# A change to a kernel

A Trainium2 kernel in raw Bass. Each change is traced through the code before it is run; then its result is given, and at the end why.

## The inputs

From the reference program:

~~~python
kernel_name = 'mk_gnn_ffn_d2_gnn_r8_c04f3a'
~~~

The reference program's inputs, by name, type and shape:

~~~text
x: float32 [1250, 768]
src: int32 [20000]
dst: int32 [20000]
L0_gnn_W0: float32 [768, 768]
L0_gnn_al0: float32 [12, 64]
L0_gnn_ar0: float32 [12, 64]
L0_gnn_b0: float32 [768]
L0_gnn_W1: float32 [768, 768]
L0_gnn_al1: float32 [12, 64]
L0_gnn_ar1: float32 [12, 64]
L0_gnn_b1: float32 [768]
L0_gnn_W2: float32 [768, 768]
L0_gnn_al2: float32 [1, 768]
L0_gnn_ar2: float32 [1, 768]
L0_gnn_b2: float32 [768]
L0_ffn_router_w: float32 [8, 768]
L0_ffn_w1: float32 [8, 256, 768]
L0_ffn_w2: float32 [8, 768, 256]
L1_gnn_W1: float32 [768, 2048]
L1_gnn_a1_src: float32 [4, 512]
L1_gnn_a1_dst: float32 [4, 512]
L1_gnn_b1: float32 [2048]
L1_gnn_W2: float32 [2048, 768]
L1_gnn_a2_src: float32 [1, 768]
L1_gnn_a2_dst: float32 [1, 768]
L1_gnn_b2: float32 [768]
L1_ffn_Wg: float32 [768, 8]
L1_ffn_W1: float32 [8, 768, 384]
L1_ffn_b1: float32 [8, 384]
L1_ffn_W2: float32 [8, 384, 768]
L1_ffn_b2: float32 [8, 768]
~~~

## The kernel

This version passes the check below. Parts that the changes do not touch are left out, as marked.

~~~python
from contextlib import ExitStack
import numpy as np
import concourse.bass as bass
from concourse import mybir
F32 = mybir.dt.float32
BF16 = mybir.dt.bfloat16
I16 = mybir.dt.int16
I32 = mybir.dt.int32
ALU = mybir.AluOpType
ACT = mybir.ActivationFunctionType
AX = mybir.AxisListType
N = 1250
P = 125
T = N // P
HALF = N // 2
HT = T // 2
E = 20000
EP = 125
PER = 4
GROUPS = E // (PER * EP)
C = 768
CK = C // 128
# ... lines 23 to 31 left out
SLOPE = 0.2
ST = 128
# ... lines 34 to 46 left out
STREAM, STREAM_TO = 3, 7
BEHIND = 4
KEEP_AT, BACK_AT, FINISH_AT_BLOCK, REUSE_AT = 4, 7, 6, 11
TURN_BANK, BACK_BANK = 7, 6
# ... lines 51 to 70 left out
class Step:
    def __init__(self, eng, sem):
        self.eng, self.sem, self.base, self.k = eng, sem, 0, 0
    def add(self, instruction):
        instruction.then_inc(self.sem, 1)
        self.k += 1
    def wait(self):
        self.eng.wait_ge(self.sem, self.base + self.k)
    def enter(self, i, per_round):
        self.kept = self.base + self.k
        self.base, self.k, self.per = self.kept + i * per_round, 0, per_round
    def leave(self, rounds):
        assert self.k == self.per, (self.k, self.per)
        self.base, self.k = self.kept + rounds * self.per, 0
class Gat:
    def __init__(self, name, heads, width, k_tiles, prep, spill, add_z, signals, before):
        self.inner = before if before is not None and before.batched else None
        self.name, self.H, self.D, self.KT = name, heads, width, k_tiles
        self.F = heads * width
        self.K = k_tiles * 128
# ... lines 91 to 106 stand in the diff
        laid = heads - own
        of_rest = [n - (u == 0) for u, n in enumerate(of)]
        of_dma = of_rest if own else of
        told = 0 if heads == 1 else 1
        self.totals = dict(
            w_in=[48, 64] if spill else [16] * 2, v_in=self.vectors, scored=T, x_in=[16 * HT * (not spill and self.inner is None)] * 2, x_free=T, half_prep=T, mid=T, prepped=T, tp_ready=G * T, xt_ready=G * T,
            zp_ready=NC * T, z_ready=NC * T, ones=1, spilled=[16 * HT * spill] * 2, elt_ready=3 * told, elt_sb=3 * told, scaled=1, el_out=16 * told,
            elb_in=[16 * n for n in of_rest], r_ready=heads, rt_ready=laid, rt_sb=laid, r_out=[16 * n for n in of_dma],
# ... lines 115 to 120 stand in the diff
        self.since = {k: [0, 0] if isinstance(v, list) else 0 for k, v in self.totals.items()}
        if before is not None:
# ... lines 123 to 130 left out
        self.w_in = signals["w_in"]
        self.v_in = signals["v_in"]
        self.scored = signals["scored"]
        self.scaled = signals["scaled"]
        self.relued = signals["relued"]
# ... lines 136 to 141 stand in the diff
        self.r2_in = signals["r2_in"]
        self.x_in = signals["x_in"]
# ... lines 144 to 147 left out
        self.tp_ready = signals["tp_ready"]
# ... lines 149 to 151 left out
        self.ones = signals["ones"]
# ... lines 153 to 170 left out
class Moe:
    def __init__(self, name, inner, balanced, bias, sem, yg_in, yg_free, before):
        self.name, self.I, self.IC, self.balanced, self.bias = name, inner, inner // 128, balanced, bias
# ... lines 174 to 179 left out
        self.tp_ready = s("tp_ready")
# ... lines 181 to 197 left out
        self.w_in = s("w_in", 2)
# ... lines 199 to 204 left out
        self.loads = 48 if bias else 32
        self.yg_in, self.yg_free, self.before = yg_in, yg_free, before
        self.y_done = s("y_done")
        self.stored = s("stored")
def graph_transformer(nc, A, out):
    ctx = ExitStack()
    with ctx:
        sems = []
        def sem(name):
            s = ctx.enter_context(nc.semaphore(name))
            sems.append(s)
            return s
        def sb(name, shape, dt=F32):
# ... lines 218 to 222 left out
        elr = sb("elr", [P, T * 24])
# ... lines 224 to 230 left out
        def carve(at, parts, width):
            assert at + width <= ARENA, (at, width)
            return arena[0:parts, at:at + width]
        P_AT, P_W = 0, 12500
        Z_AT, Z_W = P_AT + P_W, 10260
# ... lines 236 to 246 left out
        banks = [psum[:, i * 512:(i + 1) * 512] for i in range(8)]
        def dram(name, shape, dt=F32):
# ... lines 249 to 258 left out
        signals = dict(
            w_in=[sem("w_in0"), sem("w_in1")],
            v_in=sem("v_in"),
# ... lines 262 to 267 left out
            scored=sem("scored"),
            relued=sem("relued"),
# ... lines 270 to 275 stand in the diff
            r2_in=[sem("r2_in0"), sem("r2_in1")],
            x_in=[sem("x_in0"), sem("x_in1")],
# ... lines 278 to 281 left out
            tp_ready=sem("tp_ready"),
# ... lines 283 to 285 left out
            ones=sem("ones"),
# ... lines 287 to 305 left out
        layers = []
# ... lines 307 to 316 left out
        for n, L in enumerate(layers):
            L.W, L.al, L.ar = [(A["L0_gnn_W0"], A["L0_gnn_al0"], A["L0_gnn_ar0"]),
                               (A["L0_gnn_W1"], A["L0_gnn_al1"], A["L0_gnn_ar1"]),
                               (A["L0_gnn_W2"], A["L0_gnn_al2"], A["L0_gnn_ar2"]),
                               (A["L1_gnn_W1"], A["L1_gnn_a1_src"], A["L1_gnn_a1_dst"]),
                               (A["L1_gnn_W2"], A["L1_gnn_a2_src"], A["L1_gnn_a2_dst"])][n]
# ... lines 323 to 329 stand in the diff
                at = YG_AT + YG * C
            else:
# ... lines 332 to 350 left out
            if L.batched:
# ... lines 352 to 357 left out
                at += 4 * HALF
                L.rb2 = [carve(at + u * N, P, N) for u in range(2)]
# ... lines 360 to 366 stand in the diff
                L.row = [L.rb[0][:, r, :] for r in range(2)]
                L.e = [carve(at + u * HALF, P, HALF) for u in range(2)]
                at += 2 * HALF
                L.m = [carve(at + u * HALF, P, HALF) for u in range(2)]
                at += 2 * HALF
            if L.H > 1:
                L.junk = carve(at, P, HALF).bitcast(BF16)
                at += HALF
                width = HT * 64 if L.batched else L.D
# ... lines 376 to 491 left out
        tab = carve(at + 120, 1, 4 * T).bitcast(I32)
# ... lines 493 to 510 left out
        MAX_STEPS = [0, 1, 3, 4, 6, 7, 9, 10, 12, 13]
        ROWS_AT = 15
# ... lines 513 to 518 stand in the diff
            e.nop(nofuse=True)
        def graph_sync(e):
            e.dma_start(ident[:, :], A["ident"]).then_inc(gs["in"], 16)
            e.dma_start(iota, over(A["nodes"])).then_inc(gs["in"], 16)
            e.dma_start(lim, A["group_limits"]).then_inc(gs["in"], 16)
            e.dma_start(spread[:, :], A["spread"]).then_inc(gs["in"], 16)
            for j, name in enumerate(("dst", "src")):
# ... lines 526 to 536 stand in the diff
        def load_residual(e, L, M):
            e.wait_ge(L.r_ready, L.since["r_ready"] + 1)
            e.dma_start(M.wr, M.router.rearrange("(k p) e -> p k e", p=128)).then_inc(M.c_in, 16)
            e.dma_start(M.rbias, over(M.raw_bias)).then_inc(M.c_in, 16)
            e.dma_start(M.lanes, over(A["lanes"])).then_inc(M.c_in, 16)
            e.dma_start(M.order, over(A["order"])).then_inc(M.c_in, 16)
            e.dma_start(M.steps, over(A["steps"])).then_inc(M.c_in, 16)
            e.dma_start(M.node, A["node_ids"]).then_inc(M.c_in, 16)
            e.dma_start(M.lower, A["before"]).then_inc(M.c_in, 16)
            if M.bias:
                e.dma_start(M.b1, A["L1_b1"]).then_inc(M.c_in, 16)
            with e.Fori(0, HT) as i:
                for u in range(2):
# ... lines 550 to 555 stand in the diff
                    e.wait_ge(L.tp_ready, L.since["tp_ready"] + len(L.groups) * (t - 1))
                e.dma_start(L.xin[t % 2], by_tile(L.src)[:, t, :]).then_inc(L.x_in[t % 2], 16)
# ... lines 558 to 563 stand in the diff
                with e.Fori(1 if L.late else 0, HT) as i:
                    for u in range(2):
                        t = 2 * i + u
                        e.wait_ge(L.x_free, L.since["x_free"] + t + 1)
                        e.dma_start(L.xin[u], by_tile(L.src)[:, t, :]).then_inc(L.x_in[u], 16)
# ... lines 569 to 606 left out
            def load_z(h, u):
                e.dma_start(L.zh[u][:, :, 0:L.D], by_tile(z_heads[h, :, :])).then_inc(L.z_in[u], 16)
# ... lines 609 to 625 left out
            if L.spill:
                for u in range(2):
                    e.wait_ge(L.spilled[u], L.since["spilled"][u] + 16 * HT)
                e.wait_ge(L.ones, L.since["ones"] + 1)
# ... lines 630 to 649 left out
        def moe_sync(e, M, following):
# ... lines 651 to 656 left out
            def load_piece(k, lo, hi):
                rows = slice(k * 128, (k + 1) * 128)
                e.dma_start(following.w_sb[:, k, lo:hi], following.W[rows, lo:hi]).then_inc(following.w_in[k // 3], 16)
# ... lines 660 to 714 left out
        def begin_late(e, L, following):
# ... lines 716 to 718 left out
            for u in range(2):
                e.wait_ge(L.stored[u], L.since["stored"][u] + 16 * (HT * (L.H - 2) + 1))
                e.dma_start(following.xin[u][:, 0:done], by_tile(following.src)[:, u, 0:done]).then_inc(following.x_in[u], 16)
            e.wait_ge(L.p_ready, L.since["p_ready"] + 4 + 2 * T * L.H)
            e.dma_start(following.xbias, over(following.src_bias)).then_inc(following.v_in, 16)
        def gat_to_gat(e, L, following):
# ... lines 725 to 734 left out
            if following.inner is None:
                previous_stored(e, L)
            gat_sync(e, following)
# ... lines 738 to 746 stand in the diff
            p_is_free(e, layers[2])
            moe_sync(e, moes[0], layers[3])
            gat_sync(e, layers[3])
# ... lines 750 to 752 left out
        def gat_gpsimd(e, L):
            def store(h):
                for half in range(2):
                    for d in range(HT):
# ... lines 757 to 760 left out
                        e.dma_start(by_tile(L.dst)[:, j, bass.ds(h * L.D, L.D)],
                                    L.og[j % 2][:, 0:L.D]).then_inc(L.stored[j % 2], 16)
# ... lines 763 to 766 left out
        def moe_gpsimd(e, M):
            e.wait_ge(y_clear, 16 * (MAX_TILES - MIN_TILES))
            e.wait_ge(M.c_in, 128 if M.bias else 112)
# ... lines 770 to 773 left out
            e.tensor_copy(M.rows, M.list[:, 0:1]).then_inc(M.rows_ready, 1)
# ... lines 775 to 777 left out
            with e.Fori(0, n) as g:
                e.wait_ge(M.xg_in, 16 * g + 16)
                apart(e)
                e.tensor_copy(M.rows, M.list[:, bass.ds(g + 1, 1)]).then_inc(M.rows_ready, 1)
# ... lines 782 to 801 left out
        def _(e):
            e.sem_inc(gs["oh"], PER * GROUPS)
            e.sem_inc(gs["used"], PER * GROUPS + PER)
            L = layers[0]
# ... lines 806 to 812 stand in the diff
            for M in moes:
                e.sem_inc(M.xt_ready, 3)
                for u in range(2):
                    e.sem_inc(M.xn_out[u], 16)
                e.sem_inc(M.y_sb, 1)
                e.sem_inc(M.h_sb, 1)
                e.sem_inc(M.y_out, 16)
# ... lines 820 to 825 left out
        def graph_begin(e):
# ... lines 827 to 834 left out
            e.transpose(banks[7][0:2 * T, 0:GROUPS], rng, ident[0:GROUPS, 0:GROUPS]).then_inc(gs["ranges_t"], 1)
            e.wait_ge(gs["ranges"], 2)
# ... lines 837 to 848 stand in the diff
                e.wait_ge(gs["blk_sb"], b)
            for c, (_, w) in enumerate(cuts):
# ... lines 851 to 879 left out
        def gat_tensor(e, L):
            G, NC = len(L.groups), len(L.chunks)
            def transposes(t, u):
                e.wait_ge(L.prepped, L.since["prepped"] + t + 1)
                for g, (k0, n) in enumerate(L.groups):
# ... lines 885 to 888 left out
                    ins.then_inc(L.tp_ready, 1)
            def project(t, u, chunks=range(NC)):
                e.wait_ge(L.xt_ready, L.since["xt_ready"] + 2 + G * (t + 1))
                for c in chunks:
                    at, w = L.chunks[c]
                    bank = banks[2 + (u * NC + c) % L.ring]
                    e.wait_ge(L.z_ready, L.since["z_ready"] + RING - L.ring + NC * t + c + 1)
                    for k in range(L.KT):
                        ins = e.matmul(bank[0:P, 0:w], L.xt[u][:, k, :], L.w_sb[:, k, at:at + w],
                                       start=(k == 0), stop=(k == L.KT - 1))
                        if c == 0 and k == 0:
                            ins.then_inc(L.x_free, 1)
# ... lines 901 to 910 stand in the diff
                        graph_block(e, b, *told)
                    if b >= 1:
                        e.wait_ge(gs["at_sb"], 3 * b)
                        transposes(b - 1, (b - 1) % 2)
# ... lines 915 to 920 stand in the diff
                        graph_turn(e, b, 0)
                    if b + 1 < T:
                        told = graph_span(e, b + 1)
# ... lines 924 to 935 left out
            def project_first():
# ... lines 937 to 939 left out
                for part in range(2):
                    if part == 1:
                        e.wait_ge(L.w_in[1], L.since["w_in"][1] + 16)
# ... lines 943 to 950 left out
            def both(t, u, last):
                if not (last and u == 1):
                    transposes(t + 1, 1 - u)
                if L.late and isinstance(t, int) and t == 0:
                    project_first()
                else:
                    project(t, u)
            def spread_el(tiles):
                for t in tiles:
                    e.wait_ge(L.scored, L.since["scored"] + 2 + t + 1)
                    ins = e.matmul(banks[5 + t // 4][0:P, (t % 4) * P:(t % 4 + 1) * P], L.elr[:, t, 0:1].to_broadcast([P, P]),
                                   ident[0:P, 0:P], start=True, stop=True)
                ins.then_inc(L.el_spread, 1)
# ... lines 964 to 977 left out
            if L.late:
                for u in range(2):
                    both(u, u, False)
# ... lines 981 to 991 stand in the diff
                both(T - 1, 1, True)
                spread_el(range(8, T))
            for g in range(3 if L.H > 1 else 0):
                if g == 0:
                    e.wait_ge(L.scored, L.since["scored"] + 2 + T)
# ... lines 997 to 1002 left out
            def turn_r(h, u):
# ... lines 1004 to 1007 left out
                bank = banks[3 if isinstance(h, int) and h == 0 else TURN_BANK if L.batched else 0]
                e.transpose(bank[0:2 * T, 0:P], small[0:P, 64 + u * 2 * T:64 + (u + 1) * 2 * T], ident[0:P, 0:P]).then_inc(L.rt_ready, 1)
# ... lines 1010 to 1077 left out
            def batched_head(h, u, first, last):
                for j in range(2 * T):
# ... lines 1080 to 1097 left out
                        turn_r(h + 1, 1 - u)
                    if j >= BEHIND:
# ... lines 1100 to 1105 stand in the diff
            spread_r(1)
            if L.batched:
# ... lines 1108 to 1128 left out
        def turn_nodes(e, M, t):
            if t == 0:
                e.wait_ge(M.c_in, 128 if M.bias else 112)
            e.wait_ge(M.prepped, t + 1)
            for g in range(2):
# ... lines 1134 to 1137 left out
                ins.then_inc(M.tp_ready, 1)
            if t > 0:
                route_nodes(e, M, t - 1)
        def moe_tensor(e, M):
# ... lines 1142 to 1161 left out
            def expert(x, u, i):
                e.wait_ge(M.w_in[u], M.loads * (i + 1))
# ... lines 1164 to 1186 left out
        def _(e):
# ... lines 1188 to 1190 left out
            for n in range(3, 5):
                gat_tensor(e, layers[n])
            moe_tensor(e, moes[1])
# ... lines 1194 to 1199 stand in the diff
                e.wait_ge(gs["bias"], b - 1)
            for c, (at, w) in enumerate(cuts):
                ins = e.activation(a_blk[b % 2][:, at:at + w], banks[4 + c][0:P, 0:w], ACT.Copy)
            ins.then_inc(gs["blk_sb"], 1)
        def keep_turned(e, b, g):
            e.wait_ge(gs["at_ready"], 3 * b + g + 1)
            n = min(4, T - 4 * g)
            e.activation(AT[:, 4 * g:4 * g + n, b * P:(b + 1) * P],
                         banks[TURN_BANKS[g]][0:P, 0:n * P].rearrange("p (s d) -> p s d", s=n),
                         ACT.Copy).then_inc(gs["at_sb"], 1)
# ... lines 1210 to 1215 stand in the diff
            def mid(t, u):
                e.wait_ge(L.half_prep, L.since["half_prep"] + t + 1)
                if L.prep == "ln":
# ... lines 1219 to 1221 left out
            def turned(t, u):
                for g, (k0, n) in enumerate(L.groups):
                    e.wait_ge(L.tp_ready, L.since["tp_ready"] + G * t + g + 1)
                    e.activation(L.xt[u][:, k0:k0 + n, :], banks[g % 2][:, 0:n * P].rearrange("p (k n) -> p k n", k=n),
                                 ACT.Copy).then_inc(L.xt_ready, 1)
# ... lines 1227 to 1232 stand in the diff
                        e.wait_ge(L.scored, L.since["scored"] + t + 1)
                    if L.spill and c == 1 and isinstance(i, int) and i == 0:
# ... lines 1235 to 1240 left out
                    if L.batched:
                        o = L.z[:, t, at // 64:(at + w) // 64, 0:64]
                        s = bank[0:P, 0:w].rearrange("p (h f) -> p h f", f=64)
                    elif L.spill:
# ... lines 1245 to 1250 stand in the diff
                    e.wait_ge(L.z_ready, L.since["z_ready"] + RING + NC * (t + 1))
                    e.dma_start(z_heads[1:L.H, :, :].rearrange("h (t p) f -> p t h f", p=P)[:, t, :, :],
# ... lines 1253 to 1258 stand in the diff
                        mid(b, b % 2)
                    if b >= 1:
# ... lines 1261 to 1266 left out
                        keep(b - 2, b % 2, None, [1])
                    if b < T:
# ... lines 1269 to 1274 stand in the diff
                turned(0, 0)
            def around(i):
# ... lines 1277 to 1293 left out
            for g in range(3 if L.H > 1 else 0):
                n = min(4, T - 4 * g)
# ... lines 1296 to 1301 stand in the diff
                for u in range(2):
                    e.wait_ge(L.spilled[u], L.since["spilled"][u] + 16 * HT)
            def copy_row1(half):
# ... lines 1305 to 1307 left out
                e.activation(L.row[0][:, at + 4 * P:at + HALF], banks[4 + 2 * half][0:P, 0:P], ACT.Copy).then_inc(L.row1_sb, 1)
# ... lines 1309 to 1316 left out
            def rows(h, u):
                e.wait_ge(L.rt_ready, L.since["rt_ready"] + h + L.batched)
                bank = banks[3 if isinstance(h, int) and h == 0 else TURN_BANK if L.batched else 0]
                e.activation(L.rt[u], bank[0:2 * T, 0:P], ACT.Copy).then_inc(L.rt_sb, 1)
            def exps(h, u, i, js):
                for j in js:
# ... lines 1323 to 1326 left out
                    e.activation(L.e[j % 2], L.m[j % 2], ACT.Exp, bias=L.el2[:, s, bass.ds(h, 1)]).then_inc(L.e_ready, 1)
            def relu(h, u, i, j):
# ... lines 1329 to 1334 left out
                e.activation(L.r2[half][0:P, s % 3, :], L.erb[u][:, half * HALF:(half + 1) * HALF], ACT.Relu,
                             bias=L.el8[:, s, bass.ds(h, 1)], scale=1.0 - SLOPE).then_inc(L.relued, 1)
            def exponentials(h, j):
                half, s = j // T, j % T
                if vector_block(h, j):
                    e.wait_ge(L.added, L.since["added"] + heads_before(h, ADDS, ADDS + MORE) + moved_before(h) + of_vector(h, j) + 1)
                    src = L.ex[j % 4]
                else:
                    e.wait_ge(L.t_ready, L.since["t_ready"] + heads_before(h, TURNS, TURNS - MORE) - moved_before(h) + j - of_vector(h, j) + 1)
                    src = block_exponents(j)
                e.wait_ge(L.p_ready, L.since["p_ready"] + 2 * T * h + j + 1)
                apart(e)
                e.activation(L.ex[j % 4], src, ACT.Exp, bias=L.el2[:, s, bass.ds(h, 1)]).then_inc(L.e_ready, 1)
# ... lines 1348 to 1393 left out
        def moe_scalar(e, M):
# ... lines 1395 to 1419 left out
            def expert(x):
                lo, hi = span(e, M, x)
                with e.Fori(lo, hi) as g:
# ... lines 1423 to 1428 left out
                    for ci in range(M.IC):
                        src = banks[6][:, ci * ST:(ci + 1) * ST]
# ... lines 1431 to 1450 left out
        def graph_begin_vector(e, st):
# ... lines 1452 to 1486 left out
            e.tensor_copy(tab, tab_f).then_inc(gs["ranges"], 1)
# ... lines 1488 to 1499 left out
        def graph_bias(e, b):
            e.wait_ge(gs["blk_sb"], b + 1)
            e.tensor_scalar(MB[:, b, :], a_blk[b % 2], 0.0, NONE, ALU.is_equal, ALU.mult).then_inc(gs["bias"], 1)
        def add_loops(e):
            for t in range(T):
                e.tensor_tensor(AT[:, t, t * P:(t + 1) * P], AT[:, t, t * P:(t + 1) * P], ident[0:P, 0:P], ALU.add)
                e.tensor_tensor(MB[:, t, t * P:(t + 1) * P], MB[:, t, t * P:(t + 1) * P], noti[:, :], ALU.mult).then_inc(gs["loops"], 1)
# ... lines 1507 to 1516 left out
        def norm_b(e, st, o, x, u, root, root_at, done):
# ... lines 1518 to 1521 left out
            e.tensor_scalar(o, x, small[0:P, 24 + 2 * u:25 + 2 * u], inv, ALU.subtract, ALU.mult).then_inc(done, 1)
# ... lines 1523 to 1532 left out
        def gat_vector(e, st, L):
            if L is layers[0]:
                graph_begin_vector(e, st)
            elif not L.late:
                e.wait_ge(L.v_in, L.since["v_in"] + L.vectors)
            if L.batched or L.inner is None and not L.spill:
                e.memset(L.z_ones, 1.0).then_inc(L.ones, 1)
            def prep(t, u, i):
                if L.spill:
                    x = moes[0].acc[:, t, :]
                    add_outputs(e, moes[0], t)
                    e.wait_ge(moes[0].y_done, t + 1)
                    norm_a(e, st, x, u, L.half_prep)
                    e.wait_ge(L.x_free, L.since["x_free"] + t + 1)
                    norm_b(e, st, L.xin[u], x, u, L.mid, L.since["mid"] + t + 1, L.prepped)
                    return
                x = L.xin[u]
                if L.inner is not None:
                    e.wait_ge(L.x_free, L.since["x_free"] + t + 1)
                    by_head = lambda a: a.rearrange("p (h d) -> p h d", d=64)
                    st.add(e.tensor_tensor(by_head(x), L.inner.z[:, t, :, 0:64], by_head(L.xbias), ALU.add))
                    st.wait()
                    e.tensor_scalar(L.low[u], x, 0.0, None, ALU.min).then_inc(L.half_prep, 1)
                    e.wait_ge(L.mid, L.since["mid"] + t + 1)
                    e.scalar_tensor_tensor(out=x, in0=L.low[u], scalar=-1.0, in1=x, op0=ALU.add, op1=ALU.max).then_inc(L.prepped, 1)
                    return
                if L.prep == "ln":
                    e.wait_ge(L.x_in[u], L.since["x_in"][u] + 16 * (i + 1))
                    norm_a(e, st, x, u, L.half_prep)
                    norm_b(e, st, x, x, u, L.mid, L.since["mid"] + t + 1, L.prepped)
# ... lines 1563 to 1615 stand in the diff
                prep(1, 1, 0)
# ... lines 1617 to 1630 stand in the diff
            v = [small[0:P, 44:44 + T], small[0:P, 54:54 + T]]
            part = [small[0:P, 128:128 + T], small[0:P, 138:138 + T], mx]
            max_junk = L.junk if L.batched else L.sjunk
            def max_part(g, tiles):
                e.wait_ge(L.el_spread, L.since["el_spread"] + g + 1)
                n = min(4, T - 4 * g) * P
                for t in tiles:
                    st.wait()
# ... lines 1639 to 1650 stand in the diff
            def max_tile(h, u, i, t):
# ... lines 1652 to 1656 left out
            def max_end(h, u):
# ... lines 1658 to 1667 left out
                e.scalar_tensor_tensor(out=r[:, T:2 * T], in0=er, scalar=SLOPE, in1=v[1], op0=ALU.mult, op1=ALU.subtract).then_inc(L.r_ready, 1)
# ... lines 1669 to 1686 left out
            def copy_row2(half):
# ... lines 1688 to 1692 left out
                e.tensor_copy(L.row[1][:, at + 4 * P:at + HALF], banks[5 + 2 * half][0:P, 0:P]).then_inc(L.row2_sb, 1)
# ... lines 1694 to 1704 left out
            def weights(h, j):
# ... lines 1706 to 1712 left out
                if L.batched:
                    e.scalar_tensor_tensor(out=Ph[half][:, s, :], in0=L.ex[j % 4], scalar=2.0, in1=counts,
                                           op0=ALU.min, op1=ALU.mult).then_inc(L.p_ready, 1)
                    return
                e.scalar_tensor_tensor(out=Ph[half][:, s, :], in0=L.e[j % 2], scalar=2.0,
                                       in1=counts, op0=ALU.min, op1=ALU.mult).then_inc(L.p_ready, 1)
            rds = [small[0:P, 110 + half * HT:110 + (half + 1) * HT] for half in range(2)]
            def finish(h, half, tiles=range(HT)):
                rd = rds[half if L.batched else 0]
                if L.batched:
# ... lines 1723 to 1729 left out
                    e.tensor_tensor(o, sums[:, :, 0:64], rd.rearrange("p (t o) -> p t o", o=1).to_broadcast([P, HT, 64]),
                                    ALU.mult).then_inc(L.out_done, 1)
# ... lines 1732 to 1734 left out
                    for part in range(2):
                        zh = L.z[:, part * HT:(part + 1) * HT, h, 0:64]
                        st.add(e.tensor_tensor(zh, L.og[part][:, 0:HT * 64].rearrange("p (t f) -> p t f", t=HT), zh, ALU.add))
                    return
                for d in tiles:
                    j = half * HT + d
                    e.wait_ge(L.ag_ready, L.since["ag_ready"] + T * h + j + 1)
                    bank = 2 + 2 * (j if isinstance(h, int) and h == 0 and j < STREAM else j % 2)
# ... lines 1743 to 1748 left out
                    late = L.spill and isinstance(h, int) and h == L.H - 1
# ... lines 1750 to 1752 left out
                    for c, (at, w) in enumerate(L.cols):
                        w -= c
                        src = banks[bank + c][0:P, 0:w]
# ... lines 1756 to 1890 left out
            following = layers[4]
# ... lines 1892 to 1909 left out
        def moe_vector(e, st, M):
# ... lines 1911 to 1979 left out
            if M.balanced:
# ... lines 1981 to 1989 left out
                e.tensor_tensor(g[6], g[0], wide(col[1]), ALU.mult).then_inc(M.gates, 1)
            else:
                e.tensor_tensor(g[6], g[7], g[1], ALU.mult).then_inc(M.gates, 1)
# ... lines 1993 to 2006 left out
            def copy_outputs(g, u):
# ... lines 2008 to 2010 left out
                for c in range(2):
                    o, src = M.y[:, c * (C // 2):(c + 1) * (C // 2)], banks[2 + c][:, 0:C // 2]
# ... lines 2013 to 2042 left out
def kernel(**inputs):
    import concourse.bacc as bacc
    from concourse.bass_utils import run_bass_kernel_spmd as run
    a = {n: np.ascontiguousarray(inputs[n]) for n in _KEEP}
    a["L0_router"] = np.ascontiguousarray(np.asarray(inputs["L0_ffn_router_w"]).T)
# ... lines 2048 to 2053 stand in the diff
    a["order"] = np.arange(EX, 0, -1).astype(np.float32)
    a["lanes"] = np.arange(ST).astype(np.float32)
    a["no_outputs"] = np.zeros((ST, C), np.float32)
# ... lines 2057 to 2066 left out
~~~

## The check

Each version is built for the chip and then run in the instruction-level simulator with its race detector on. The run must end, and the outputs must be finite and agree with the reference within bounds. A version can fail by a data race, a semaphore race, a deadlock, NaN or inf, wrong values, a read of memory that it has not written, or a refusal by the build. The simulator fills memory that was never written with NaN and refuses most reads of bytes that still belong to an earlier tile.

## Change 1, to the kernel above

~~~diff
--- before.py
+++ after.py
@@ -91,16 +91,18 @@
         self.prep, self.spill, self.add_z = prep, spill, add_z
         self.batched = width == 64
         self.late = k_tiles == 16
+        self.told = not spill and not self.late
+        self.extra = 2 * heads if self.told else 0
         self.groups = [(g, min(4, k_tiles - g)) for g in range(0, k_tiles, 4)]
         if spill:
             self.chunks = [(h * width, width) for h in range(heads)]
             self.ring = 2
         else:
-            self.chunks = [(0, self.F // 2), (self.F // 2, self.F // 2)]
+            self.chunks = [(0, self.F // 2), (self.F // 2, self.F // 2 + self.extra)]
             self.ring = 2
         self.cols = [(0, width + 1)] if self.batched else [(0, width // 2), (width // 2, width // 2 + 1)]
         bias = prep == "elu"
-        self.vectors = 48 if bias else 32
+        self.vectors = 16 * bias + 32 * (not self.told)
         G, NC, of = len(self.groups), len(self.chunks), [(heads + 1) // 2, heads // 2]
         banks = 2 * heads if self.batched else T * heads
         own = not self.batched
@@ -115,6 +117,7 @@
             el_spread=3, r_first=1, r_spread=2, row1_sb=2, row2_sb=2,
             rb_in=[16 * n * own for n in of_dma], relued=(2 * T * heads - len(FIRST_LEAN)) * self.batched, t_ready=(TURNS * heads - MORE - moved_before(heads)) * self.batched,
             added=(ADDS * heads + MORE + moved_before(heads)) * self.batched, rb2_in=[16 * n * self.batched for n in of_rest],
+            wt_in=32 * self.told, wa_ready=self.told, wa_kept=self.told and self.inner is not None, wa_in=self.told,
             sums_sb=2 * heads * self.batched, back=2 * heads * self.batched,
             er_in=[16 * n * self.batched for n in of], r2_in=[48 * heads * self.batched] * 2, z_in=[16 * n * spill for n in of_dma], e_ready=2 * T * heads, leaned=2 * T * heads * (not self.batched),
             p_ready=2 * T * heads, p_free=2 * heads * (not self.batched), ag_ready=banks, out_done=banks, stored=[(8 * banks - 16) * (heads > 1 and not self.batched)] * 2)
@@ -136,6 +139,10 @@
         self.t_ready = signals["t_ready"]
         self.added = signals["added"]
         self.sums_sb = signals["sums_sb"]
+        self.wt_in = signals["wt_in"]
+        self.wa_ready = signals["wa_ready"]
+        self.wa_kept = signals["wa_kept"]
+        self.wa_in = signals["wa_in"]
         self.back = signals["back"]
         self.rb2_in = signals["rb2_in"]
         self.er_in = signals["er_in"]
@@ -270,6 +277,10 @@
             t_ready=sem("t_ready"),
             added=sem("added"),
             sums_sb=sem("sums_sb"),
+            wt_in=sem("wt_in"),
+            wa_ready=sem("wa_ready"),
+            wa_kept=sem("wa_kept"),
+            wa_in=sem("wa_in"),
             back=sem("back"),
             rb2_in=[sem("rb2_in0"), sem("rb2_in1")],
             er_in=[sem("er_in0"), sem("er_in1")],
@@ -323,7 +334,12 @@
             L.src = [A["x"], None, None, None, raw3][n]
             L.src_bias = [None, A["L0_gnn_b0"], A["L0_gnn_b1"], None, A["L1_gnn_b1"]][n]
             L.dst = raw3
-            L.w_sb = carve(P_AT, 128, L.KT * L.F).rearrange("p (k f) -> p k f", k=L.KT)
+            L.w_sb = carve(P_AT, 128, L.KT * (L.F + L.extra)).rearrange("p (k f) -> p k f", k=L.KT)
+            if L.told:
+                L.wt = carve(P_AT + CK * (C + 24), 128, CK * C).rearrange("p (f k) -> p f k", f=CK)
+                L.spots = carve(Z_AT + 9060, 128, CK * L.extra).rearrange("p (f e) -> p f e", f=CK)
+                L.wa = carve(Z_AT + 9210, 128, CK * L.extra).rearrange("p (k e) -> p k e", k=CK)
+                L.turned_w, L.turned_a = A["L0_wt" + L.name[1]], A["L0_spots" + L.name[1]]
             at = S_AT
             if L.spill:
                 L.xin = [carve(XN_AT + u * L.K, P, L.K) for u in range(2)]
@@ -360,7 +376,7 @@
                 at += 2 * N
                 L.row = [carve(Z_AT + T * 12 * 65, P, N), L.rb2[0]]
                 L.sums = carve(Z_AT + T * 12 * 65, 65, HALF)
-                L.last_sums = [carve(P_AT + CK * C + half * HALF, 65, HALF) for half in range(2)]
+                L.last_sums = [carve(P_AT + CK * (C + 24) + half * HALF, 65, HALF) for half in range(2)]
             else:
                 L.rb = [carve(at + u * 2 * N, P, 2 * N).rearrange("p (r d) -> p r d", r=2) for u in range(min(2, L.H))]
                 at += 2 * N * min(2, L.H)
@@ -513,6 +529,7 @@
         TURN_BANKS = (7, 0, 1)
         TURN_EARLY, ROWS_EARLY = 7, 8
         TURN_FIRST, ROWS_FIRST = 13, 14
+        EARLY_MAXES = [0, 2, 4, 7, T]
         FIRST_MAXES = [0, 0] + [1] * 16 + [2, 2]
         NODES_AT = {3: [0], 4: [1], 5: [2, 3], 6: [4, 5], 7: [6], 8: [7], 9: [8]}
         def apart(e):
@@ -526,11 +543,11 @@
                 e.dma_start(e_nat[j], A[name].rearrange("(j e) -> j e", j=GROUPS)).then_inc(gs["in"], 16)
         def load_projection(e, L, part):
             rows = slice(part * L.KT // 2, (part + 1) * L.KT // 2)
-            e.dma_start(L.w_sb[:, rows, :], L.W.rearrange("(k p) f -> p k f", p=128)[:, rows, :]).then_inc(L.w_in[part], 16)
+            e.dma_start(L.w_sb[:, rows, 0:L.F], L.W.rearrange("(k p) f -> p k f", p=128)[:, rows, :]).then_inc(L.w_in[part], 16)
         def load_vectors(e, L):
             if L.late:
                 e.wait_ge(L.v_in, L.since["v_in"] + 16)
-            for u, r in enumerate((L.al, L.ar)):
+            for u, r in enumerate(() if L.told else (L.al, L.ar)):
                 e.dma_start(L.al_b[u].rearrange("p h d -> p (h d)"), over(r.rearrange("h d -> (h d)"))).then_inc(L.v_in, 16)
             if L.src_bias is not None and not L.late:
                 e.dma_start(L.xbias, over(L.src_bias)).then_inc(L.v_in, 16)
@@ -550,6 +567,9 @@
                     t = 2 * i + u
                     e.wait_ge(L.out_done, L.since["out_done"] + t + 1)
                     e.dma_start(M.rawt[u], by_tile(M.res)[:, t, :]).then_inc(M.x_in[u], 16)
+        def load_turned(e, L):
+            e.dma_start(L.spots, L.turned_a.rearrange("(f p) e -> p f e", p=128)).then_inc(L.wt_in, 16)
+            e.dma_start(L.wt, L.turned_w.rearrange("(f p) k -> p f k", p=128)).then_inc(L.wt_in, 16)
         def load_first_tiles(e, L, tiles):
             for t in tiles:
                 if t >= 2:
@@ -558,6 +578,9 @@
         def gat_sync(e, L):
             if not L.spill:
                 load_vectors(e, L)
+            if L is layers[1]:
+                e.wait_ge(L.tp_ready, L.since["tp_ready"] + len(L.groups))
+                load_turned(e, layers[2])
             if L is layers[0]:
                 load_first_tiles(e, L, range(2, T))
             elif not L.spill and L.inner is None:
@@ -738,9 +761,12 @@
         @block.sync
         def _(e):
             graph_sync(e)
+            load_turned(e, layers[0])
             load_first_tiles(e, layers[0], range(2))
             for part in range(2):
                 load_projection(e, layers[0], part)
+            e.wait_ge(layers[0].wa_ready, 1)
+            load_turned(e, layers[1])
             gat_sync(e, layers[0])
             gat_to_gat(e, layers[0], layers[1])
             gat_to_gat(e, layers[1], layers[2])
@@ -806,7 +832,6 @@
             e.sem_inc(L.x_free, 2)
             e.sem_inc(L.p_free, 2)
             e.sem_inc(L.p_ready, 4)
-            e.sem_inc(L.scored, 2)
             e.sem_inc(L.out_done, 2)
             with e.Fori(MIN_TILES, MAX_TILES) as g:
                 e.dma_start(y_rows.rearrange("(g p) f -> p g f", p=ST)[:, g, :], A["no_outputs"]).then_inc(y_clear, 16)
@@ -837,12 +862,17 @@
             e.transpose(banks[6][0:1, 0:2 * T], red, ident[0:2 * T, 0:2 * T]).then_inc(gs["ranges_t"], 1)
             e.wait_ge(gs["ranges"], 3)
             e.wait_ge(gs["zero"], 1)
+        def weigh(e, L, bank):
+            e.wait_ge(L.wt_in, L.since["wt_in"] + 32)
+            for k in range(CK):
+                for f in range(CK):
+                    ins = e.matmul(bank[:, k * L.extra:(k + 1) * L.extra], L.wt[:, f, k * 128:(k + 1) * 128], L.spots[:, f, :],
+                                   start=(f == 0), stop=(f == CK - 1))
+            ins.then_inc(L.wa_ready, 1)
         def graph_span(e, b):
-            return [load() for load in graph_bounds(e, b)]
-        def graph_bounds(e, b):
-            return (lambda: e.value_load(tab[0:1, b:b + 1], min_val=0, max_val=GROUPS - 1),
-                    lambda: e.value_load(tab[0:1, T + b:T + b + 1], min_val=1, max_val=GROUPS),
-                    lambda: e.value_load(tab[0:1, 2 * T + b:2 * T + b + 1], min_val=0, max_val=T * GROUPS))
+            return (e.value_load(tab[0:1, b:b + 1], min_val=0, max_val=GROUPS - 1),
+                    e.value_load(tab[0:1, T + b:T + b + 1], min_val=1, max_val=GROUPS),
+                    e.value_load(tab[0:1, 2 * T + b:2 * T + b + 1], min_val=0, max_val=T * GROUPS))
         def graph_block(e, b, lo, hi, before):
             acc = [banks[4 + c][0:P, 0:w] for c, (_, w) in enumerate(cuts)]
             if b >= 1:
@@ -901,10 +931,13 @@
                     ins.then_inc(L.zp_ready, 1)
             if L is not layers[0]:
                 transposes(0, 0)
+            if L.told and L is not layers[0]:
+                e.wait_ge(L.wa_in, L.since["wa_in"] + 1)
             for c in range(0 if L is layers[0] else 1 if L.late else 2):
                 e.wait_ge(L.w_in[c], L.since["w_in"][c] + L.totals["w_in"][c])
             def project_with_graph():
                 graph_begin(e)
+                weigh(e, L, banks[3])
                 told = graph_span(e, 0)
                 for b in range(T + 1):
                     if b < T:
@@ -915,6 +948,7 @@
                     if b == 2:
                         for c in range(2):
                             e.wait_ge(L.w_in[c], L.since["w_in"][c] + L.totals["w_in"][c])
+                        e.wait_ge(L.wa_in, 1)
                     if b >= 2:
                         project(b - 2, b % 2, [0])
                     if b < T:
@@ -981,11 +1015,13 @@
             if L is layers[0]:
                 project_with_graph()
             else:
-                with e.Fori(1 if L.late else 0, HT - 2) as i:
+                with e.Fori(1 if L.late else 0, HT - 3) as i:
                     for u in range(2):
                         both(2 * i + u, u, False)
+                both(T - 6, 0, False)
+                spread_el(range(0, 4))
+                both(T - 5, 1, False)
                 both(T - 4, 0, False)
-                spread_el(range(0, 4))
                 both(T - 3, 1, False)
                 both(T - 2, 0, True)
                 spread_el(range(4, 8))
@@ -1100,6 +1136,10 @@
                         sum_block(h, (j - BEHIND) // T, (j - BEHIND) % T)
                     elif not first:
                         sum_block(h - 1, 1, T + j - BEHIND)
+            following = layers[layers.index(L) + 1] if L.batched else None
+            if following is not None:
+                weigh(e, following, banks[4])
+                e.wait_ge(following.wa_kept, following.since["wa_kept"] + 1)
             spread_r(0)
             if L.batched:
                 turn_r(0, 0)
@@ -1194,6 +1234,10 @@
         def graph_begin_scalar(e):
             e.wait_ge(gs["et_ready"], 1)
             e.activation(e_t.rearrange("p w a j -> p (w a j)"), banks[7][0:EP, 0:2 * PER * GROUPS], ACT.Copy).then_inc(gs["et_sb"], 1)
+        def keep_weighed(e, L, bank, o):
+            e.wait_ge(L.wa_ready, L.since["wa_ready"] + 1)
+            src = bank[:, 0:CK * L.extra].rearrange("p (k e) -> p k e", k=CK)
+            return e.activation(o, src, ACT.Copy)
         def keep_block(e, b):
             e.wait_ge(gs["blk_ready"], b + 1)
             if b >= 2:
@@ -1210,6 +1254,7 @@
         def gat_scalar(e, L):
             G, NC = len(L.groups), len(L.chunks)
             if L is layers[0]:
+                e.sem_inc(L.scored, 2)
                 e.sem_inc(L.xt_ready, 2)
                 e.sem_inc(L.z_ready, RING)
                 e.sem_inc(L.e_ready, 2)
@@ -1227,6 +1272,7 @@
             def keep(t, u, i, chunks=range(NC)):
                 for c in chunks:
                     at, w = L.chunks[c]
+                    w -= L.extra * (c == 1)
                     bank = banks[2 + (u * NC + c) % L.ring]
                     e.wait_ge(L.zp_ready, L.since["zp_ready"] + NC * t + c + 1)
                     if L.spill and c == 1:
@@ -1245,6 +1291,8 @@
                         o, s = L.stage[u][:, c - 1, :] if c else L.zh[0][:, t, 0:w], bank[0:P, 0:w]
                     else:
                         o, s = L.z[:, t, at:at + w], bank[0:P, 0:w]
+                    if L.told and c == 1:
+                        e.activation(L.elr[:, t, :], bank[0:P, w:w + L.extra], ACT.Copy).then_inc(L.scored, 1)
                     ins = e.activation(o, s, ACT.Copy)
                     ins.then_inc(L.z_ready, 1)
                 if L.spill:
@@ -1253,6 +1301,7 @@
                                 L.stage[u]).then_inc(L.spilled[u], 16)
             def keep_with_graph():
                 graph_begin_scalar(e)
+                keep_weighed(e, L, banks[3], L.w_sb[:, :, L.F:L.F + L.extra]).then_inc(L.wa_in, 1)
                 for b in range(T + 1):
                     if b < T:
                         keep_block(e, b)
@@ -1269,6 +1318,9 @@
                         keep_turned(e, b, 1)
                         keep_turned(e, b, 2)
                 keep(T - 1, 1, None)
+            if L.told and L is not layers[0]:
+                e.wait_ge(L.wa_kept, L.since["wa_kept"] + 1)
+                e.activation(L.w_sb[:, :, L.F:L.F + L.extra], L.wa, ACT.Copy).then_inc(L.wa_in, 1)
             if L is not layers[0]:
                 mid(0, 0)
                 mid(1, 1)
@@ -1296,6 +1348,8 @@
                 e.wait_ge(L.elt_ready, L.since["elt_ready"] + g + 1)
                 e.activation(L.elt[0:2 * L.H, 4 * g * P:(4 * g + n) * P], banks[g % 2][0:2 * L.H, 0:n * P], ACT.Copy).then_inc(L.elt_sb, 1)
             if L.batched:
+                following = layers[layers.index(L) + 1]
+                keep_weighed(e, following, banks[4], following.wa).then_inc(following.wa_kept, 1)
                 e.wait_ge(L.el_out, L.since["el_out"] + 16)
             e.wait_ge(L.scaled, L.since["scaled"] + 1)
             if L.spill:
@@ -1563,53 +1617,35 @@
                     return
                 low_half(e, st, L, t, u, i)
                 elu_half(e, L, t, u)
-            def score(t, u, behind=None):
+            def score(t, u):
+                if L.told:
+                    return
                 if L.late and t == 0:
                     e.wait_ge(L.v_in, L.since["v_in"] + L.vectors)
                 e.wait_ge(L.z_ready, L.since["z_ready"] + RING + len(L.chunks) * (t + 1))
-                if not L.batched:
-                    for h in range(L.H):
-                        zt = L.z[:, t, 0:C] if not L.spill else L.stage[u][:, h - 1, :] if h else L.zh[0][:, t, 0:L.D]
-                        for r in range(2):
-                            st.wait()
-                            apart(e)
-                            ins = e.tensor_tensor_reduce(L.sjunk[:, 0:L.D], zt, L.al_b[r][:, h, :], 1.0, 0.0, ALU.mult, ALU.add,
-                                                         L.elr[:, t, r * L.H + h:r * L.H + h + 1])
-                            if h < L.H - 1 or r == 0:
-                                st.add(ins)
-                    ins.then_inc(L.scored, 1)
-                    e.wait_ge(L.scored, L.since["scored"] + 2 + t + 1)
-                    return
-                zt = L.z[:, t, :, 0:64]
-                for r in range(2):
-                    st.wait()
-                    st.add(e.tensor_tensor(L.prod, zt, L.al_b[r], ALU.mult))
-                    if behind is not None:
-                        behind(r)
-                    st.wait()
-                    ins = e.tensor_reduce(L.elr[:, t, r * L.H:(r + 1) * L.H], L.prod, AX.X, ALU.add)
-                    if r == 0:
-                        st.add(ins)
+                for h in range(L.H):
+                    zt = L.z[:, t, 0:C] if not L.spill else L.stage[u][:, h - 1, :] if h else L.zh[0][:, t, 0:L.D]
+                    for r in range(2):
+                        st.wait()
+                        apart(e)
+                        ins = e.tensor_tensor_reduce(L.sjunk[:, 0:L.D], zt, L.al_b[r][:, h, :], 1.0, 0.0, ALU.mult, ALU.add,
+                                                     L.elr[:, t, r * L.H + h:r * L.H + h + 1])
+                        if h < L.H - 1 or r == 0:
+                            st.add(ins)
                 ins.then_inc(L.scored, 1)
                 e.wait_ge(L.scored, L.since["scored"] + 2 + t + 1)
             if L.inner is not None:
                 st.wait()
             def prepare_with_graph():
-                told = [load() for load in graph_bounds(e, 0)]
+                told = graph_span(e, 0)
                 for b in range(T):
                     u, x = b % 2, L.xin[b % 2]
                     one_hots(e, b, *told)
                     e.wait_ge(L.x_in[u], L.since["x_in"][u] + 16 * (b // 2 + 1))
                     norm_a(e, st, x, u, L.half_prep)
-                    told, loads = [], graph_bounds(e, b + 1) if b + 1 < T else []
-                    if b == 3:
-                        e.wait_ge(L.v_in, L.since["v_in"] + L.vectors)
-                    if b >= 3:
-                        score(b - 3, (b - 3) % 2, lambda r, told=told, loads=loads: told.append(loads[r]()) if loads else None)
+                    told = graph_span(e, b + 1) if b + 1 < T else None
                     norm_b(e, st, x, x, u, L.mid, L.since["mid"] + b + 1, L.prepped)
-                    told += [load() for load in loads[len(told):]]
                     graph_bias(e, b)
-                score(T - 3, 1)
                 e.wait_ge(gs["bias"], T)
             if not L.late and L is not layers[0]:
                 prep(0, 0, 0)
@@ -1617,14 +1653,14 @@
             if L is layers[0]:
                 prepare_with_graph()
             elif L.batched:
-                with e.Fori(0, HT - 1) as i:
-                    st.enter(i, 6 + (8 if L.prep == "ln" else 2))
+                with e.Fori(0, HT - 3) as i:
+                    st.enter(i, 2)
                     for u in range(2):
                         prep(2 * i + 2 + u, u, i + 1)
                         score(2 * i + u, u)
-                    st.leave(HT - 1)
+                    st.leave(HT - 3)
             else:
-                for t in range(T - 2):
+                for t in range(T - 6):
                     prep(t + 2, t % 2, t // 2 + 1)
                     score(t, t % 2)
             mx = small[0:P, 32:32 + T]
@@ -1639,12 +1675,19 @@
                     apart(e)
                     st.add(e.tensor_tensor_reduce(max_junk[:, 0:n], banks[5 + g][0:P, 0:n], MB[:, t, 4 * g * P:4 * g * P + n], 1.0, -3.0e38,
                                                   ALU.add, ALU.max, part[g][:, t:t + 1]))
-            if not L.batched and L.inner is not None:
-                e.memset(L.z_ones, 1.0).then_inc(L.ones, 1)
-            max_part(0, range(T))
+            if L is layers[0]:
+                max_part(0, range(T))
+            for t in range(T - 2 if L is layers[0] else T - 6, T - 2):
+                prep(t + 2, t % 2, t // 2 + 1)
+                if t == T - 3 and not L.batched and L.inner is not None:
+                    e.memset(L.z_ones, 1.0).then_inc(L.ones, 1)
+                score(t, t % 2)
+                max_part(0, range(EARLY_MAXES[t - T + 6], EARLY_MAXES[t - T + 7]))
             score(T - 2, 0)
-            max_part(1, range(T))
+            max_part(1, range(0, HT + 1))
             score(T - 1, 1)
+            max_part(1, range(HT + 1, T))
+            e.wait_ge(L.scored, L.since["scored"] + 2 + T)
             st.add(e.tensor_scalar(L.el2, L.elr[:, :, 0:L.H], SLOPE, None, ALU.mult))
             e.tensor_scalar(L.el8, L.elr[:, :, 0:L.H], 1.0 - SLOPE, None, ALU.mult).then_inc(L.scaled, 1)
             e.wait_ge(L.scaled, L.since["scaled"] + 1)
@@ -2048,6 +2091,14 @@
     a["L0_w1"] = np.ascontiguousarray(np.asarray(inputs["L0_ffn_w1"]).transpose(0, 2, 1))
     a["L0_w2"] = np.ascontiguousarray(np.asarray(inputs["L0_ffn_w2"]).transpose(0, 2, 1))
     a["L1_b1"] = np.ascontiguousarray(np.asarray(inputs["L1_ffn_b1"]).reshape(EX, -1, 128).transpose(2, 0, 1))
+    for n in range(3):
+        a[f"L0_wt{n}"] = np.ascontiguousarray(a[f"L0_gnn_W{n}"].T)
+        heads, width = a[f"L0_gnn_al{n}"].shape
+        spots = np.zeros((heads, width, 2, heads), np.float32)
+        for r, name in enumerate(("al", "ar")):
+            for h in range(heads):
+                spots[h, :, r, h] = a[f"L0_gnn_{name}{n}"][h]
+        a[f"L0_spots{n}"] = np.ascontiguousarray(spots.reshape(heads * width, 2 * heads))
     a["ident"] = np.eye(128, dtype=np.float32)
     a["spread"] = np.concatenate([np.eye(P), np.ones((1, P))]).astype(np.float32)
     a["nodes"] = np.arange(N, dtype=np.int16)
~~~

### Trace

**Step 1. Hunks in order.**
- `Gat`: `told`, `extra`, wider second chunk, `vectors`, four new totals and signals, four semaphores.
- Carves: `w_sb` widened; `wt`, `spots`, `wa` added; `last_sums` moved by 144 columns.
- `EARLY_MAXES` added. `load_projection` writes columns 0:F. `al_b` loads are dropped for told layers.
- Sync: `load_turned` for layers 0, 1 and 2.
- The first `scored` increment of 2 moves from gpsimd to scalar.
- Tensor: `weigh` on bank 3 (layer 0) and bank 4 (following layer); `wa_in` waits; first `spread_el` two tiles earlier.
- Scalar: `keep_weighed`, copy of `elr` from PSUM, copy of `wa` into `w_sb`.
- Vector: `score` returns for told layers; loops shortened; `max_part` spread out; `z_ones` memset moved.
- Host: transposed weights and `spots`.

**Step 2. Shapes.** Batched layers have H=12, F=768, KT=6, extra=24. Chunk 1 is (384, 408), and 408 fp32 columns fit one bank. In `keep`, `w -= L.extra * (c == 1)` restores 384, so the z slice is heads 6 to 12, and `bank[0:P, 384:408]` goes to `elr`. Layer 2, if it has one head, has extra=2 and chunk 386. The `spots` rows are (head, width) and columns (r, head), which matches `elr` index `r * L.H + h`. The product x·(W·a) is the old score. The values agree apart from rounding.

**Step 3. Weigh arithmetic.** `L.wt[:, f, k*128:...]` has partition f' and column k, so the stationary operand transposed gives W rows k by `spots`. Six groups share a bank, each finished before the next starts. By the Trainium skill's PSUM page, a `first_mm` clears bits and not data, so finished columns survive. The output is 144 columns.

**Step 4. SBUF spans.** `w_sb` is 0..4752, `wt` 4752..9360, inside P_W=12500. Row 0 ends at Z+7800+1250=9050; `spots` is 9060..9204, `wa` 9210..9354, inside 10260. Does `last_sums` meet the next `w_sb`? It starts at 4752, where `w_sb` ends. The graph's carves and the projection carves at lines 332 to 350 are left out, so an overlap of them with `wt` cannot be tested.

**Step 5. Can `wt` be overwritten too early?** Layer 0 `wt`: sync waits `layers[0].wa_ready` 1, attached to the last matmul, before `load_turned(e, layers[1])`. Layer 1's weigh runs in layer 0 before `spread_r(0)`. Ph in the same region is written by `weights`, which needs scalar's `e_ready`; scalar runs `keep_weighed` first. Layer 2's load waits for the two `tp_ready` of layer 1's tile 0; that tile needs the finished z of layer 0, and TensorE's matmuls complete in order, so the Ph and `last_sums` reads are past. `wt_in` stands at 32, 64, 96, each wait on the full count with no later load yet issued.

**Step 6. Semaphore totals.** `wa_ready`: 1, 2, 3. `wa_kept`: layer 0 contributes 0, then 1 and 2. `wa_in`: 1, 2, 3. Bools add as integers. Every wait uses `since + 1`, so each meets the right increment.

**Step 7. Banks.** Layer 0's weigh is in bank 3, read by scalar before `wa_in`; tensor waits `wa_in` 1 at b=2, before the first projection. Bank 4: scalar's last `keep_block` precedes its last `scored`, which tensor has waited for at the elt stage. `spread_r` then waits for `wa_kept`. No conflict remains there.

**Step 8. Does sync hang?** It waits for layer 0's weigh, which needs only graph setup and loads already issued; tiles 2 and up follow. In layer 1 it waits for `tp_ready` after `load_vectors` has loaded `xbias`; `transposes(0, 0)` comes before the `w_in` wait. No cycle.

**Step 9. Is `w_sb`'s tail written over live Ph?** Scalar writes columns 768:792 at the start of layer 1, over Ph[0]. Its printed wait is only `wa_kept`, its own old increment. Tensor's reads of head 11, half 0, must be over. That depends on whether scalar waited for the sums of that head; lines 1348 to 1393 are left out. `last_sums` itself lies in Ph[0], so whoever writes it must first have waited for those reads. If scalar is that engine, the order holds. This stays a residual risk.

**Step 10. Early maxima, layer 1.** The Fori runs i=0,1: preps 2..5, two `st.add` per round, matching `st.enter(i, 2)`. Then t=4: prep(6) waits `x_free` 7, met by project(4). `max_part(0, range(0, 2))` waits for `el_spread` 1. Tensor after `both(T - 6)` needs `scored` 2+4; project(4) already needs tile 3 kept. No need for prep(7) arises. t=5: tiles 2,3; t=6: 4..6; t=7: prep(9), 7..9. All ten are covered. `max_part(1)` covers 0..5 and 6..9.

**Step 11. Tensor loop.** Fori(0,2) gives tiles 0..3, then 4, 5, 6, 7, 8, 9. The late layer does 0,1, then Fori(1,2) gives 2,3. Layers 3 and 4 run vector preps 2..5, then 6..9 with scores 4..7. Bank 5 is not in the projection ring (2, 3) nor in the transposes (0, 1).

**Step 12. Scratch for the early maxima.** Non-batched layers use `sjunk`, already shared with `score` and ordered by `st.wait` and `scored`. Layer 1 uses `L.junk`, now written while xin and both xt are live. The old code wrote it during project(9), so it avoids `xt[1]`; its place against xin and `xt[0]` is in left-out lines. It follows four HALF and two or more N widths, well along S, which makes an overlap less likely without closing it.

**Step 13. Removed waits.** Vector no longer waits `z_ready` in told layers. `elr` reads are guarded by `scored` since+2+T. In layers 0 and 1 z is read much later, behind `e_ready`, which is later on scalar. Overwriting `elr` in the next layer runs vector → `prepped` → tensor → `zp_ready` → scalar. `vectors` is 0 for layer 0 and 16 for layers 1 and 2, equal to the `xbias` load. The `z_ones` memset in layer 2 follows prep(9), the last read of the inner z, and touches columns scalar does not write.

**Step 14. Weighing.** No printed line leads to a failure. The riskiest new access is scalar's write of `w_sb[:, :, L.F:...]` over Ph[0]; only left-out code in the last head can fully close it, though the placement of `last_sums` supports the order. The `junk` placement is second. The `wt` reuse is closed by `e.wait_ge(layers[0].wa_ready, 1)` and the `tp_ready` wait. The forecast is a pass, with a data race as the main alternative.

Verdict before the run: it passes the check (chance of passing: 71 in 100).

### Result

The version passed the check. It also gave the right result on a Trainium2 chip.

## Why change 1 passed

A near version failed with a semaphore race:

~~~text
SemaphoreRace: Activation (I-10275) increments semaphore 109:scored from 10 to 11 and is not ordered after PE (I-2910)'s wait for it >= 9, which can be met by Pool (I-1358) (incremented it to 2) and also by this update: on hardware the wait may pass after either.
~~~

From that version to this one:

~~~diff
--- before.py
+++ after.py
@@ -118,5 +118,5 @@
             rb_in=[16 * n * own for n in of_dma], relued=(2 * T * heads - len(FIRST_LEAN)) * self.batched, t_ready=(TURNS * heads - MORE - moved_before(heads)) * self.batched,
             added=(ADDS * heads + MORE + moved_before(heads)) * self.batched, rb2_in=[16 * n * self.batched for n in of_rest],
-            wt_in=32 * self.told, wa_ready=self.told, wa_kept=self.told, wa_in=self.told,
+            wt_in=32 * self.told, wa_ready=self.told, wa_kept=self.told and self.inner is not None, wa_in=self.told,
             sums_sb=2 * heads * self.batched, back=2 * heads * self.batched,
             er_in=[16 * n * self.batched for n in of], r2_in=[48 * heads * self.batched] * 2, z_in=[16 * n * spill for n in of_dma], e_ready=2 * T * heads, leaned=2 * T * heads * (not self.batched),
@@ -833,5 +833,4 @@
             e.sem_inc(L.p_free, 2)
             e.sem_inc(L.p_ready, 4)
-            e.sem_inc(L.scored, 2)
             e.sem_inc(L.out_done, 2)
             with e.Fori(MIN_TILES, MAX_TILES) as g:
@@ -1256,4 +1255,5 @@
             G, NC = len(L.groups), len(L.chunks)
             if L is layers[0]:
+                e.sem_inc(L.scored, 2)
                 e.sem_inc(L.xt_ready, 2)
                 e.sem_inc(L.z_ready, RING)
~~~

`scored` is where the change could most easily have broken. In told layers the increment for each tile moves from Vector to Activation: `e.activation(L.elr[:, t, :], ...).then_inc(L.scored, 1)`. `spread_el` waits for `since + 2 + t + 1`, which counts the start credit of 2, so each increment that such a wait does not count, and that could help to meet it in place of the credit, must be ordered after the wait, or after the credit and the other increments that it counts.

In the near version the credit came from Pool. The message shows PE's wait for >= 9, which is tile 6 in layer 0. It can be met by Pool's increment to 2 plus seven Activation increments. If Pool is late, it can also be met by nine Activation increments, the ninth being the one from 10 to 11. Nothing on Activation waited for Pool's 2, and the message says that the ninth increment was not ordered after PE's wait either, so the same wait had two possible sets of increments. The rule comes from the message.

The older kernel kept its credit on Pool safely. Vector did the scoring and, after each tile, waited for `L.since["scored"] + 2 + t + 1`, a count that its own increments could not reach without the credit. The change removes that per-tile wait for told layers.

Here `e.sem_inc(L.scored, 2)` stands in `gat_scalar`, ahead of Activation's own increments on the same engine. Before layer 3, where Vector scores again, Vector waits for `L.since["scored"] + 2 + T`, so the handover back is ordered.

The diff also repairs a second fault, which the message does not report. The near version counted one `wa_kept` increment for layer 0, but the printed code gives `wa_kept` only for a following layer. By the totals, the first wait, for `following.since["wa_kept"] + 1`, would then ask for 2 where only 1 can come, which would be a deadlock. That is read from the code; the reported failure is the race on `scored`.

As far as `scored` alone goes, a late credit in the near version would only delay PE, since a count of 9 always includes at least seven tiles. That is reasoning from the code, not run on a chip.

The trace in hindsight. The forecast was right, but the trace did not examine the `scored` credit, where the near version's reported fault lay. Step 1 lists that the `scored` credit "moves from gpsimd to scalar", and no later step asks why. Step 6 counts only the new semaphores, where it rightly gives layer 0 a `wa_kept` total of 0, and of `scored` step 13 checks only that it guards the `elr` reads.



Steps 4, 9 and 12 rested on left-out lines: the other carves, the last head's waits and the place of `L.junk`. The clean run reports no race or stale read on those buffers in the simulator. The correct chip result agrees, but does not prove every order. The feared write of `w_sb[:, :, L.F:...]` over Ph[0] brought no failure, though the line that orders it stays unprinted.

To carry over. When a semaphore's increments move to another engine, check which engine gives its start credit and whether a removed wait was what ordered that credit before the later increments. Each increment that a `>=` wait does not count, but that could help to meet it in place of one that it counts, must be ordered after that wait or after the increments that it counts.
